# A change to a kernel

A Trainium2 kernel in raw Bass. Each change is traced through the code before it is run; then its result is given, and at the end why.

## The inputs

The reference program's inputs, by name, type and shape:

~~~text
x: float32 [8, 256, 256]
condB_tauraws: float32 [8]
cond_256: float32 [8, 64]
condB_bn2: float32 [8]
cond_1024: float32 [8, 256]
itok_B_0_2: int32 [8]
itok_B_0_6: int32 [8]
itok_B_0_63: int32 [8]
L0_cond_tau_ctx: float32 []
L0_cond_Wg: float32 [256, 512]
L0_cond_bg: float32 [256]
L0_cond_Wn1: float32 [64, 256]
L0_cond_bn1: float32 [64]
L0_cond_Wsoma: float32 [256, 256]
L0_cond_bsoma: float32 [256]
L0_cond_Wtemp: float32 [256, 256]
L0_cond_btemp: float32 [256]
L0_cond_Wout: float32 [256, 256]
L0_cond_gamma: float32 [256]
L0_cond_beta: float32 [256]
L0_attn_in_proj_w: float32 [256, 1056]
L0_attn_conv_k: float32 [4, 1, 1056]
L0_attn_conv_b: float32 [1056]
L0_attn_theta: float32 [1, 1, 32, 16, 1]
L0_attn_decay_slopes: float32 [28]
L0_attn_anchor_slopes: float32 [4]
L0_attn_score_scale: float32 [32]
L0_attn_deriv_logits: float32 [3]
L0_attn_W_re: float32 [16, 16]
L0_attn_W_im: float32 [16, 16]
L0_attn_norm_scale: float32 [32]
L0_attn_out_proj_w: float32 [512, 256]
L0_cond2_W1: float32 [256, 64]
L0_cond2_b1: float32 [64]
L0_cond2_v: float32 [64]
L0_ffn_gate_w: float32 [256, 8]
L0_ffn_ew1: float32 [8, 256, 512]
L0_ffn_ew2: float32 [8, 256, 512]
L0_ffn_ew3: float32 [8, 512, 256]
L0_ffn_sw1: float32 [256, 512]
L0_ffn_sw2: float32 [256, 512]
L0_ffn_sw3: float32 [512, 256]
L1_cond_down_w: float32 [8, 256, 128]
L1_cond_down_b: float32 [8, 128]
L1_cond_up_w: float32 [8, 128, 256]
L1_cond_up_b: float32 [8, 256]
L1_cond_ln_g: float32 [8, 256]
L1_cond_ln_b: float32 [8, 256]
L1_attn_wq: float32 [256, 256]
L1_attn_wk: float32 [256, 256]
L1_attn_wv: float32 [256, 256]
L1_attn_wo: float32 [256, 256]
L1_attn_gq: float32 [256]
L1_attn_gk: float32 [256]
L1_attn_gv: float32 [256]
L1_attn_go: float32 [256]
L1_cond2_W: float32 [64, 256, 256]
L1_cond2_b: float32 [64, 256]
L1_ffn_weight: float32 [256, 256]
L1_ffn_bias: float32 [256]
~~~

## The kernel

This version passes the check below. Parts that the changes do not touch are left out, as marked.

~~~python
from contextlib import ExitStack
import concourse.bass as bass
import numpy as np
from concourse import mybir
F32 = mybir.dt.float32
BF16 = mybir.dt.bfloat16
F16 = mybir.dt.float16
I32 = mybir.dt.int32
ACT = mybir.ActivationFunctionType
ALU = mybir.AluOpType
AX = mybir.AxisListType
P = 128
B, S, D = 8, 256, 256
# ... lines 14 to 16 left out
NS = T // P
DC = D // P
# ... lines 19 to 24 left out
TAPS = 4
# ... lines 26 to 31 left out
NH, HD = 16, 16
# ... lines 33 to 38 left out
VEC_COLS = [("tau", 1 + ND), ("deriv", 3), ("bg", DC), ("btemp", DC), ("bsoma", DC), ("gamma", DC), ("beta", DC),
            ("bn1", 1), ("bn2", 1), ("blend", DC * ND), ("conv_k", TAPS * 9), ("conv_b", 9), ("theta", IC),
            ("slope", 1), ("score_scale", 1), ("norm_re", 1), ("norm_im", 1), ("b1", 1), ("fbias", DC),
            ("eps5", 1), ("eps6", 1), ("half_pi", 1), ("zero", 1)]
# ... lines 43 to 48 left out
WEIGHTS = {
    "w_g": (P, (2 * DC, D)), "w_n1": (P, (DC, HID)), "w_n2": (HID, (ND,)), "w_soma": (P, (DC, D)),
    "w_temp": (P, (DC, D)), "w_out": (P, (DC, D)), "w_in": (P, (DC, C_IN)), "w_re": (P, (P,)), "w_im": (P, (P,)),
    "w_proj": (P, (IC, D)), "w_1": (P, (DC, HID)), "v_col": (HID, (1,)), "w_route": (P, (DC, NE)),
}
CONSTS = {
    "ident": (P, (P,)), "ones": (P, (1,)), "head_sum": (P, (IC, HEADS_B)),
    "pool_count": (P, (3, 2)), "dist": (HEADS_B, (S,)), "head_sel": (HEADS_B, (IC, P)),
    "causal": (P, (P,)), "expert_no": (P, (NS, NE)),
}
EARLY = ["ident", "ones", "w_n1", "w_soma", "w_g", "w_n2", "dist", "w_temp", "w_out"]
MID = ["w_in", "head_sel", "head_sum", "w_re", "w_im", "w_proj", "w_1", "v_col", "pool_count", "w_route",
       "expert_no"]
# ... lines 62 to 68 stand in the diff
        self.sem, self.per_tile, self.before, self.given = sem, per_tile, before, 0
    def at(self, t, k, u=None):
        if u is None:
            return t * self.per_tile + (self.before + k)
        return t * (2 * self.per_tile) + (self.before + 2 * (k - 1) + u + 1)
def adaln_attention_ffn(nc, dram, out):
    with ExitStack() as ctx:
        def sb(name, shape, dt=F32):
            return ctx.enter_context(nc.sbuf_tensor(name, shape, dt))
        signals = []
        def signal(name, per_tile=1, before=0):
            signals.append((name, Signal(ctx.enter_context(nc.semaphore(name)), per_tile, before)))
            return signals[-1][1]
        def further(last, n, per_tile):
            signals.append((signals[0][0], Signal(last.sem, per_tile, last.before + n * last.per_tile)))
# ... lines 84 to 86 left out
        def col(name, k=0, p=P):
            at = VEC[name][0] + k
            return vecs[0:p, at:at + 1]
        expert_w = sb("expert_w", [P, EXPERTS, 2 * DC * FF + FC * D])
# ... lines 91 to 93 left out
        def down_weight(m, c):
            at = 2 * DC * FF + m * D + c * P
# ... lines 96 to 109 left out
        tern_vo = sb("tern_vo", [P, 2, DC, D], BF16)
        w_scale = sb("w_scale", [P, 8])
        qk_scale = sb("qk_scale", [P, 1])
        f8_w = sb("f8_w", [P, DC, D], BF16)
# ... lines 114 to 124 left out
        EXPERT = 2 * DC * FF + FC * D
        arena_b = spare[:, 5 * EXPERT:5 * EXPERT + UNITS * T]
        class Stream:
            def __init__(self, u, arena):
# ... lines 129 to 132 left out
                def rows(a, n=2):
                    return unit(a, n).rearrange("p (s d) -> p s d", s=NS)
                self.unit, self.chunk, self.rows = unit, chunks, rows
# ... lines 136 to 140 left out
                self.scaled = [chunks(6, 2), chunks(8, 2)]
# ... lines 142 to 144 left out
                self.temporal, self.cond_rows = chunks(2, 2), rows(4)
# ... lines 146 to 157 left out
                self.x1_rows, self.pooled, self.pooled_rows = rows(9), chunks(20, 2), rows(11)
                self.picked = [rows(5), rows(7)] if u else \
                    [spare[:, 13 * 1024 + k * 1024:][:, 0:1024].rearrange("p (s d) -> p s d", s=NS) for k in (0, 1)]
                self.bottle, self.adapt_y = unit(2), rows(3)
                self.attn_in, self.scaled_in = rows(5), rows(7)
                self.int_rows = unit(9).bitcast(BF16).rearrange("p (s d) -> p s d", s=NS)
                self.int_tt = unit(10).bitcast(BF16).rearrange("p (c n) -> p c n", c=DC)
                self.q_t, self.k_t, self.v_rows = chunks(11, 4), chunks(15, 4), rows(19)
# ... lines 166 to 169 left out
                self.head_out, self.yscale_b = rows(9), unit(3)
                self.y_rows = unit(11).bitcast(BF16).rearrange("p (s d) -> p s d", s=NS)
# ... lines 172 to 186 left out
            def sm(self, at, n, p=P):
                return self.small[0:p, at:at + n]
# ... lines 189 to 198 left out
        streams = [Stream(0, arena_a), Stream(1, arena_b)]
        A = streams[0]
        sm = A.sm
# ... lines 202 to 207 left out
        zeros = spare[:, 5 * EXPERT + UNITS * T:5 * EXPERT + UNITS * T + D]
        pooled_in, x1_in = [A.chunk(0, 2), A.chunk(2, 2)], [A.chunk(4, 2), A.chunk(6, 2)]
        rows_in = [A.rows(8), A.rows(10)]
# ... lines 211 to 218 left out
        rows_dram = nc.dram_tensor("rows_scratch", (TILES, P, NS, D), F32).ap()
        slot_in_dram = nc.dram_tensor("slot_in_scratch", (SLOTS, P, D), F32).ap()
        slot_out_dram = nc.dram_tensor("slot_out_scratch", (SLOTS, P, D), F32).ap()
# ... lines 222 to 234 left out
        dve_chain_1 = signal("dve_chain_1", CHAIN["dve_1"])
        act_chain_1 = signal("act_chain_1", CHAIN["act_1"])
# ... lines 237 to 337 left out
        pe_picked_t = signal("pe_picked_t")
        x2_whole = signal("x2_whole")
        dve_chain_3 = further(dve_chain_1, PAIRS, CHAIN["dve_3"])
        act_chain_3 = further(act_chain_1, PAIRS, CHAIN["act_3"])
        NG = 12 * BT
        pe_bottle = signal("pe_bottle")
        bottle_ready = signal("bottle_ready")
        pe_adapt = signal("pe_adapt")
        adapt_stats = further(cond_stats, TILES, 1)
# ... lines 347 to 352 stand in the diff
        pe_scale = signal("pe_scale", 2)
        diag_ready = signal("diag_ready", 2)
        scale_ready = signal("scale_ready", 2)
        pe_q = signal("pe_q")
        q_ready = signal("q_ready")
        pe_k = signal("pe_k")
        k_ready = signal("k_ready")
        pe_v = signal("pe_v")
        v_ready = signal("v_ready")
# ... lines 362 to 377 left out
        class Group:
            def __init__(self, n):
# ... lines 380 to 384 left out
                self.first, self.last = k in (0, 4), k in (3, 11)
# ... lines 386 to 393 left out
        def _(sp):
            def load(name, dst, sig):
                sp.dma_start(dst, dram[name]).then_inc(sig.sem, 16)
            def fetch(dst, src, t, sig):
                sp.dma_start(dst, src[bass.ds(t, 1)].rearrange("a p c n -> (a p) c n")).then_inc(sig.sem, 16)
            def keep(dst, t, src, sig):
                sp.dma_start(dst[bass.ds(t, 1)].rearrange("a p c n -> (a p) c n"), src).then_inc(sig.sem, 16)
# ... lines 401 to 414 left out
            sp.dma_start(slot_in_dram.rearrange("n p d -> p n d"),
                         zeros[:, None, :].broadcast_to([P, SLOTS, D])).then_inc(slots_zeroed.sem, 16)
# ... lines 417 to 460 left out
            with sp.Fori(0, PAIRS) as t:
                for u in (0, 1):
# ... lines 463 to 467 left out
                    for b in range(BT):
                        if b:
                            who = sp.value_load(ids_row[0:1, bass.ds(first + b, 1)])
                        def own(dst, name, pattern, to=None):
                            src = dram[name][bass.ds(who, 1)].rearrange(pattern)
                            sp.dma_start(dst, src if to is None else src.broadcast_to(to)).then_inc(own_in[u].sem, 16)
# ... lines 474 to 477 left out
                        own(s.adapt_rows[:, 0, b, :], "ln_g", "a b d -> (a b) d", [P, D])
                        own(s.adapt_rows[:, 1, b, :], "ln_b", "a b d -> (a b) d", [P, D])
# ... lines 480 to 488 left out
        def _(pool):
# ... lines 490 to 508 left out
            for t in range(TILES):
# ... lines 510 to 514 left out
                for c in range(2):
                    for k in range(NS):
                        at = bass.IndirectOffsetOnAxis(ap=slots[:, c, t * NS + k:t * NS + k + 1], axis=0)
                        nc.gpsimd.indirect_dma_start(streams[u].picked[c][:, k, :], None, slot_out_rows, at,
                                                     bounds_check=SLOTS * P - 1).then_inc(gathered[u].sem, 16)
        @block.scalar
        def _(act):
# ... lines 522 to 528 left out
            setup(a(sm(0, 1, HEADS_B), col("slope", 0, HEADS_B), ACT.Abs))
            setup(a(sm(1, 1, HEADS_B), sm(0, 1, HEADS_B), ACT.Exp, scale=-1.0))
# ... lines 531 to 534 left out
            setup(a(time_w[:, :], time_w[:, :], ACT.Exp, scale=slope[:, 0:1]))
            chain = act_chain_1
            def step(t, ins, sig=None):
                sig = sig or chain
                sig.given += 1
                ins.then_inc(sig.sem, 1)
                act.wait_ge(sig.sem, t * period(sig) + (sig.before + sig.given))
            def condition(t):
                for u, s in enumerate(streams):
                    act.wait_ge(pe_soma.sem, pe_soma.at(t, 1, u))
                    step(t, a(s.h1, s.bank(0, p=HID), ACT.Gelu, bias=col("bn1", 0, HID)), h1_ready)
                    step(t, a(s.soma[:, 0, :], s.bank(1), ACT.Gelu, bias=col("bsoma", 0)))
                    step(t, a(s.soma[:, 1, :], s.bank(2), ACT.Gelu, bias=col("bsoma", 1)), soma_ready)
                for u, s in enumerate(streams):
                    act.wait_ge(pe_gate.sem, pe_gate.at(t, 1, u))
                    step(t, a(s.gate_t[:, 0, :], s.bank(3), ACT.Tanh, bias=half_b[:, 0:1], scale=0.5))
                    step(t, a(s.gate_t[:, 1, :], s.bank(0), ACT.Tanh, bias=half_b[:, 1:2], scale=0.5), gate_tanh)
                for u, s in enumerate(streams):
                    act.wait_ge(pe_mod.sem, pe_mod.at(t, 1, u))
                    step(t, a(s.mod, s.bank(1, p=ND), ACT.Tanh, bias=half_b[0:ND, 4:5], scale=0.5), mod_tanh)
# ... lines 555 to 557 left out
                for u, s in enumerate(streams):
                    act.wait_ge(pe_temp.sem, pe_temp.at(t, 1, u))
                    step(t, a(s.gate_t[:, 0, :], s.bank(2), ACT.Tanh, bias=half_b[:, 2:3], scale=0.5))
                    step(t, a(s.gate_t[:, 1, :], s.bank(3), ACT.Tanh, bias=half_b[:, 3:4], scale=0.5), temp_tanh)
                for u, s in enumerate(streams):
                    act.wait_ge(cond_stats.sem, cond_stats.at(t, 1, u))
                    step(t, a(s.sm(0, NS), s.stat_var, ACT.Sqrt, bias=col("eps5"), scale=0.25), cond_std)
                for u, s in enumerate(streams):
                    act.wait_ge(pe_cond_t.sem, pe_cond_t.at(t, 1, u))
                    step(t, a(s.cond[:, 0, :], s.bank(2), ACT.Identity, bias=col("beta", 0), scale=col("gamma", 0)))
                    step(t, a(s.cond[:, 1, :], s.bank(3), ACT.Identity, bias=col("beta", 1), scale=col("gamma", 1)),
                         cond_ready)
            def z_out(t, s, bank, which, chunk, copied, p=P):
                step(t, a(s.conv[which][0:p, :], s.bank(bank, p=p), ACT.Identity,
                          bias=col("conv_b", chunk, p), scale=col("conv_k", TAPS * chunk + TAPS - 1, p)))
                step(t, a(s.zpad[0:p, which, :, TAPS - 1:], s.bank(bank, p=p).rearrange("p (b n) -> p b n", b=BT),
                          ACT.Copy), copied)
            def scan_attention(t):
# ... lines 576 to 587 left out
                for c in range(IC):
                    for u, s in enumerate(streams):
                        act.wait_ge(val_ready.sem, val_ready.at(t, c + 1, u))
                        step(t, a(s.turns, s.conv[0], ACT.Identity, bias=col("zero"), scale=theta_turns[:, c:c + 1]))
                        step(t, a(s.phi, s.conv[0], ACT.Identity, bias=col("zero"), scale=col("theta", c)), phi_ready)
                    for u, s in enumerate(streams):
                        act.wait_ge(gconv_ready.sem, gconv_ready.at(t, c + 1, u))
                        step(t, a(s.gtanh, s.conv[1], ACT.Tanh, scale=0.5), gtanh_ready)
                    for u, s in enumerate(streams):
                        act.wait_ge(angle_ready.sem, angle_ready.at(t, c + 1, u))
                        step(t, a(s.turns, s.conv[0], ACT.Identity, bias=deriv[:, 1:2], scale=deriv[:, 3:4]), linear_ready)
                    for u, s in enumerate(streams):
# ... lines 600 to 603 left out
                        step(t, a(s.cos_t, s.angle, ACT.Sin, bias=col("half_pi"), scale=-1.0), trig_ready)
# ... lines 605 to 614 left out
                for u, s in enumerate(streams):
                    act.wait_ge(pe_sq.sem, pe_sq.at(t, IC, u))
                    step(t, a(s.rms_b, s.bank(3, p=HEADS_B), ACT.Sqrt, bias=col("eps5", 0, HEADS_B)), rms_sqrt)
            def pool_prompt(t):
                for u, s in enumerate(streams):
# ... lines 620 to 622 left out
                    step(t, a(s.score_h, s.bank(0, p=HID), ACT.Tanh, bias=col("b1", 0, HID)), score_hid)
                for u, s in enumerate(streams):
                    act.wait_ge(score_max.sem, score_max.at(t, 1, u))
                    for g in range(4):
                        step(t, a(s.pool_w[:, g, :], s.masked[:, g, :], ACT.Exp, bias=s.sm(8 + g, 1),
# ... lines 628 to 640 left out
            def shared_expert(t):
                for n in range(2 * FC):
                    act.wait_ge(pe_up.sem, pe_up.at(t, n + 1))
                    step(t, a(act_h[n % 2], psum[:, 3 + n % 2, :], ACT.Tanh, scale=0.5), h_tanh)
            def slot_tanh_of(i, k):
                q = k % 2
                act.wait_ge(pe_slot_h.sem, pe_slot_h.at(i, k + 1))
                a(slot_h[q], psum[:, q, :], ACT.Tanh, scale=0.5).then_inc(slot_tanh.sem, 1)
            def slot_out_of(i, k):
                q = k % 2
                act.wait_ge(pe_slot_g_t.sem, pe_slot_g_t.at(i, k + 1))
                a(slot_g_t[q], psum[:, 4, :].rearrange("p (c n) -> p c n", c=FC), ACT.Copy).then_inc(slot_g_t_ready.sem, 1)
                act.wait_ge(pe_slot_out.sem, pe_slot_out.at(i, k + 1))
                act.wait_ge(slot_stored[q].sem, slot_stored[q].at(i, 0))
                a(slot_out[:, q, :], psum[:, 6, 0:D], ACT.Copy).then_inc(slot_out_ready.sem, 1)
# ... lines 656 to 670 stand in the diff
                step(t, a(s.sm(204, NS), s.sm(200, NS), ACT.Sqrt, bias=col("eps6"), scale=1.0 / D), done)
            def attention(t):
                for u, s in enumerate(streams):
# ... lines 674 to 679 stand in the diff
                    for u, s in enumerate(streams):
                        if g == 0:
                            act.wait_ge(pe_q.sem, pe_q.at(t, 1, u))
                            step(t, a(s.q_t, s.bank(0, 4), ACT.Copy), q_ready)
                        if g == 1:
                            act.wait_ge(pe_scale.sem, pe_scale.at(t, 1, u))
                            step(t, a(s.kscale_b, s.bank(2), ACT.Copy), scale_ready)
                def probs_out(n, u, s):
                    g = group(n)
                    act.wait_ge(row_max.sem, row_max.at(t, n + 1, u))
                    if n >= 2:
                        act.wait_ge(pe_probs_t.sem, pe_probs_t.at(t, n - 1, u))
                    for j, head in enumerate(g.heads):
                        cols = slice(j * g.width, (j + 1) * g.width)
                        step(t, a(s.probs[n % 2][:, cols], s.bank(n % 2)[:, cols], ACT.Exp,
                                  bias=s.sm(320 + g.s * NH + head, 1), scale=s.sm(216 + g.s, 1),
                                  accum_out=s.sm(384 + g.s * NH + head, 1)), probs_ready if j == len(g.heads) - 1 else None)
                for n in range(NG + 1):
                    if n < NG:
                        for u, s in enumerate(streams):
                            probs_out(n, u, s)
                    if n and group(n - 1).last:
                        for u, s in enumerate(streams):
                            act.wait_ge(pe_heads.sem, pe_heads.at(t, n, u))
                            step(t, a(s.heads_t, s.bank(3), ACT.Copy), heads_t_ready)
                for u, s in enumerate(streams):
# ... lines 706 to 711 stand in the diff
                    step(t, a(s.yscale_b, s.bank(2), ACT.Copy), scale_ready)
            def last_ffn(t):
                for u, s in enumerate(streams):
                    act.wait_ge(pe_f8.sem, pe_f8.at(t, 1, u))
                    step(t, a(s.half_t, s.bank(2, 2), ACT.Copy), half_ready)
            with act.Fori(0, PAIRS) as t:
                condition(t)
                scan_attention(t)
                pool_prompt(t)
            with act.Fori(0, PAIRS) as t:
                shared_expert(t)
            slot_tanh_of(0, 0)
            with act.Fori(0, SLOT_PAIRS - 1) as i:
                for k in (1, 2):
                    slot_tanh_of(i, k)
                    slot_out_of(i, k - 1)
            slot_tanh_of(SLOT_PAIRS - 1, 1)
            slot_out_of(SLOT_PAIRS - 1, 0)
# ... lines 730 to 736 stand in the diff
        def _(dve):
            v = nc.vector
            def setup(ins):
                setup_dve.given += 1
                ins.then_inc(setup_dve.sem, 1)
                dve.wait_ge(setup_dve.sem, setup_dve.given)
            def round_to_even(dst, src):
                return v.tensor_scalar(dst, src, MAGIC, MAGIC, ALU.add, ALU.subtract)
            dve.wait_ge(loads["early"].sem, 16 * N_EARLY)
# ... lines 746 to 748 left out
            setup(v.tensor_tensor(blend[:, :, :], raw_blend, sm(20, DC)[:, :, None].broadcast_to([P, DC, ND]), ALU.subtract))
# ... lines 750 to 755 left out
            setup(v.tensor_scalar(half_b[0:ND, 2 * DC:2 * DC + 1], col("bn2", 0, ND), 0.5, None, ALU.mult))
# ... lines 757 to 768 left out
            setup(v.tensor_scalar(r, col("slope", 0, HEADS_B), 0.0, None, ALU.max))
# ... lines 770 to 776 left out
            setup(v.tensor_tensor(blend[:, :, :], blend[:, :, :], sm(20, DC)[:, :, None].broadcast_to([P, DC, ND]),
# ... lines 778 to 784 left out
            setup(v.tensor_scalar(w["w_re"][:, :], w["w_re"][:, :], col("norm_re"), 0.5, ALU.mult, ALU.mult))
            setup(v.tensor_scalar(w["w_im"][:, :], w["w_im"][:, :], col("norm_im"), 0.5, ALU.mult, ALU.mult))
# ... lines 787 to 795 left out
            setup(v.tensor_copy(causal_a[:, :].rearrange("p (k n) -> p k n", k=4),
                                w["causal"][:, None, :].broadcast_to([P, 4, P])))
# ... lines 798 to 801 left out
            setup(v.tensor_scalar(w_scale[:, 0:4], psum[:, 0, 0:4], 1.0 / (D * D), 1e-5, ALU.mult, ALU.max))
# ... lines 803 to 815 left out
            def float8_values(run, val, tmp, dst):
# ... lines 817 to 820 left out
                run(v.tensor_tensor(dst, val, tmp, ALU.subtract))
            float8_values(setup, raw_f8, f8_tmp, f8_w[:, :, :].rearrange("p c d -> p (c d)"))
            chain = dve_chain_1
            def step(t, ins, sig=None, wait=True):
                sig = sig or chain
                sig.given += 1
                ins.then_inc(sig.sem, 1)
                at = (sig.sem, t * period(sig) + (sig.before + sig.given))
                if wait:
                    dve.wait_ge(*at)
                return at
            def averages(t, dst, src, decay_col, last):
                for c in range(DC):
                    for b in range(BT):
                        tokens = slice(b * S, (b + 1) * S)
                        end = (c, b) == (DC - 1, BT - 1)
                        step(t, v.tensor_tensor_scan(dst[:, c, tokens], decay_col.broadcast_to([P, S]), src[:, c, tokens],
                                                     0.0, ALU.mult, ALU.add), last if end else None, wait=end)
            def row_stats(t, s, rows, last):
                for k in range(NS):
                    step(t, v.bn_stats(s.sm(32 + 6 * k, 6), rows[:, k, :]), wait=k == NS - 1)
                step(t, v.memset(s.sm(620, 1), 0.0), wait=False)
                for k in range(NS):
                    end = k == NS - 1
                    step(t, v.bn_aggr(s.sm(24 + 2 * k, 2), s.sm(32 + 6 * k, 6)), last if end else None, wait=end)
            def condition(t):
# ... lines 847 to 855 left out
                for d in range(ND):
                    for u, s in enumerate(streams):
                        dve.wait_ge(pe_mod_rows.sem, pe_mod_rows.at(t, d + 1, u))
                        for c in range(DC):
                            step(t, v.scalar_tensor_tensor(s.scaled[d % 2][:, c, :], s.gated[:, c, :], blend[:, c, d:d + 1],
# ... lines 861 to 863 left out
                        averages(t, s.trace[d % 2], s.scaled[d % 2], decay[:, 1 + d:2 + d], trace_ready)
# ... lines 865 to 878 left out
            def tap(t, s, which, chunk, p, j, last):
                acc = s.conv[which][0:p, :].rearrange("p (b n) -> p b n", b=BT)
                return step(t, v.scalar_tensor_tensor(acc, s.zpad[0:p, which, :, j:j + S],
                                                      col("conv_k", TAPS * chunk + j, p), acc, ALU.mult, ALU.add),
                            last if j == TAPS - 2 else None, wait=False)
            def scan_attention(t):
# ... lines 885 to 893 left out
                for u, s in enumerate(streams):
                    raw = s.conv[0][0:HEADS_B, :]
                    dve.wait_ge(*done[u])
                    done[u] = step(t, v.tensor_scalar(raw, raw, col("score_scale", 0, HEADS_B), 20.0, ALU.mult, ALU.min),
# ... lines 898 to 902 left out
                for u, s in enumerate(streams):
                    dve.wait_ge(p_exp.sem, p_exp.at(t, 1, u))
                    by_batch = s.p_t.rearrange("p (b n) -> p b n", b=BT)
                    step(t, v.tensor_tensor(by_batch, by_batch, time_w[:, None, :].broadcast_to([HEADS_B, BT, S]), ALU.mult))
                    for b in range(BT):
                        tokens = slice(b * S, (b + 1) * S)
                        step(t, v.tensor_tensor_scan(s.inv_den[:, tokens], one[0:HEADS_B, :].broadcast_to([HEADS_B, S]),
# ... lines 910 to 912 left out
                def convolutions(c):
                    for u, s in enumerate(streams):
                        done = [None, None]
                        dve.wait_ge(val_copied.sem, val_copied.at(t, c + 1, u))
                        for j in range(TAPS - 1):
                            for which, chunk, last in ((0, c, val_ready), (1, IC + c, gconv_ready)):
# ... lines 919 to 922 left out
                                done[which] = tap(t, s, which, chunk, P, j, last)
                convolutions(0)
                for c in range(IC):
                    done = [None, None]
                    for u, s in enumerate(streams):
                        dve.wait_ge(phi_ready.sem, phi_ready.at(t, c + 1, u))
                        done[u] = step(t, round_to_even(s.turns, s.turns), wait=False)
# ... lines 930 to 948 left out
                    for u, s in enumerate(streams):
# ... lines 950 to 954 left out
                        for mean, part, at in ((s.mean_re, s.cos_t, weighed[0]), (s.mean_im, s.sin_t, weighed[1])):
                            dve.wait_ge(*at)
                            for b in range(BT):
                                tokens = slice(b * S, (b + 1) * S)
                                at = step(t, v.tensor_tensor_scan(mean[:, tokens], one.broadcast_to([P, S]), part[:, tokens],
# ... lines 960 to 979 left out
            def pool_prompt(t):
# ... lines 981 to 990 left out
                for u, s in enumerate(streams):
                    dve.wait_ge(pe_score.sem, pe_score.at(t, 1, u))
                    for b in range(BT):
                        dst = s.masked[:, 2 * b:2 * b + 2, :]
                        for k in range(3):
                            src = s.bank(1)[:, b * S:(b + 1) * S][:, None, :].broadcast_to([P, 2, S]) if k == 0 else dst
                            step(t, v.scalar_tensor_tensor(dst, pool_mask[:, k, :, :], s.sm(600 + 3 * b + k, 1), src,
# ... lines 998 to 1006 left out
            def route(t):
                number = w["expert_no"][:, :, :]
                top1, top2, which, e2, w1, w2 = 164, 168, 172, 160, 176, 180
                for u, s in enumerate(streams):
                    def cols(at):
                        return s.sm(at, NS * NE).rearrange("p (s e) -> p s e", s=NS)
                    def wide(at):
                        return s.sm(at, NS)[:, :, None].broadcast_to([P, NS, NE])
# ... lines 1015 to 1017 left out
                    for top, onehot in ((top1, first), (top2, second)):
                        step(t, v.tensor_reduce(out=s.sm(top, NS), in_=score, axis=AX.X, op=ALU.max))
                        step(t, v.tensor_tensor(tmp, score, wide(top), ALU.is_lt))
# ... lines 1021 to 1023 left out
                        if top == top1:
# ... lines 1025 to 1036 left out
            def order():
# ... lines 1038 to 1050 left out
                one = w["ones"][:, 0:1].broadcast_to([P, N])
# ... lines 1052 to 1054 left out
                sort(round_to_even(blocks, blocks))
# ... lines 1056 to 1062 left out
                sort(v.tensor_tensor(cols(run), cols(run), shift[:, :, None].broadcast_to([P, NE, BLOCKS]), ALU.add))
# ... lines 1064 to 1070 left out
                sort(v.tensor_tensor(ended, slot_block,
                                     end[0:1, None, 0:NE - 1].broadcast_to([1, SLOTS, NE - 1]), ALU.is_ge))
# ... lines 1073 to 1088 left out
            def slot_gate(i, k):
                q = k % 2
                dve.wait_ge(slot_tanh.sem, slot_tanh.at(i, k + 1))
                v.scalar_tensor_tensor(slot_h[q], slot_h[q], 1.0, psum[:, q, :], ALU.add, ALU.mult) \
                    .then_inc(slot_h_ready.sem, 1)
                dve.wait_ge(slot_h_ready.sem, slot_h_ready.at(i, k + 1))
                dve.wait_ge(pe_slot_u.sem, pe_slot_u.at(i, k + 1))
                v.scalar_tensor_tensor(slot_g[q], slot_h[q], 0.5, psum[:, 2 + q, :], ALU.mult, ALU.mult) \
                    .then_inc(slot_g_ready.sem, 1)
            def slot_tokens(i, k):
# ... lines 1099 to 1109 stand in the diff
                            row, share, end = s.picked[0][:, k, :], s.sm(608 + NS * c + k, 1), k == NS - 1
                            if c == 0:
                                step(t, v.tensor_scalar(row, row, share, None, ALU.mult), wait=end)
                            else:
                                step(t, v.scalar_tensor_tensor(row, s.picked[1][:, k, :], share, row, ALU.mult, ALU.add),
                                     picked_sum if end else None, wait=end)
# ... lines 1116 to 1126 stand in the diff
                        step(t, v.tensor_scalar(s.attn_in[:, k, :], s.token_banks(1)[:, k, :], s.stat[:, k, 0:1],
                                                s.sm(4 + k, 1), ALU.subtract, ALU.mult), wait=k == NS - 1)
                    dve.wait_ge(own_in[u].sem, own_in[u].at(t, 8 * BT * 16))
                    for k, op in ((0, ALU.mult), (1, ALU.add)):
                        for b in range(BT):
# ... lines 1132 to 1138 stand in the diff
                step(t, v.tensor_reduce(out=top, in_=s.scaled_in, axis=AX.X, op=ALU.max, apply_absolute_value=True))
# ... lines 1140 to 1148 stand in the diff
                    step(t, v.tensor_scalar(s.row_diag[:, k, :], w["ident"][:, :], s.sm(at + k, 1), None, ALU.mult),
                         last if end else None, wait=end)
            def attention(t):
                dve.wait_ge(g_rows_in.sem, 16)
                for g in range(3):
                    for u, s in enumerate(streams):
# ... lines 1155 to 1163 stand in the diff
                        if g == 1:
# ... lines 1165 to 1170 stand in the diff
                    dve.wait_ge(out_stored[u].sem, out_stored[u].at(t, 0))
                    step(t, v.tensor_tensor(s.k_t, s.bank(0, 4), s.kscale_b[:, None, :].broadcast_to([P, 4, T]), ALU.mult),
                         k_ready)
                for u, s in enumerate(streams):
                    dve.wait_ge(pe_v.sem, pe_v.at(t, 1, u))
                    for k in range(NS):
                        end = k == NS - 1
                        step(t, v.tensor_scalar(s.v_rows[:, k, :], s.token_banks(2)[:, k, :], s.sm(232 + k, 1), None,
                                                ALU.mult), v_ready if end else None, wait=end)
# ... lines 1180 to 1194 left out
                def quotients(n, u, s):
                    g = group(n)
                    if g.last:
# ... lines 1198 to 1200 left out
                        for odd in (0, 1):
                            two = s.bank(2).rearrange("p (g x) -> p g x", g=NH // 2)[:, :, odd * 48:odd * 48 + HD]
                            out = s.head_out[:, g.s, :].rearrange("p (g o d) -> p g o d", g=NH // 2, o=2)[:, :, odd, :]
                            share = sums[:, odd:NH:2][:, :, None].broadcast_to([P, NH // 2, HD])
# ... lines 1205 to 1208 left out
                    for u, s in enumerate(streams):
                        if n + 1 < NG:
                            maxima(n + 1, u, s)
                        if n >= 2:
                            quotients(n - 2, u, s)
                    for u, s in enumerate(streams):
                        probs_t_out(n, u, s)
                for u, s in enumerate(streams):
                    quotients(NG - 1, u, s)
# ... lines 1218 to 1226 stand in the diff
                    step(t, v.tensor_tensor(s.f8_a[:, 0, :], s.bank(3), s.yscale_b, ALU.mult), wait=False)
                    step(t, v.tensor_tensor(s.f8_a[:, 1, :], s.bank(0), s.yscale_b, ALU.mult))
                    step(t, v.tensor_tensor(s.x, s.x, s.f8_a, ALU.add), x3_ready)
            def last_ffn(t):
                for u, s in enumerate(streams):
                    dve.wait_ge(pe_cat.sem, pe_cat.at(t, 1, u))
                    for c in range(DC):
                        for b in range(BT):
                            tokens = slice(b * S, (b + 1) * S)
# ... lines 1236 to 1242 left out
                for u, s in enumerate(streams):
                    dve.wait_ge(half_ready.sem, half_ready.at(t, 1, u))
                    for c in range(DC):
                        end = c == DC - 1
                        step(t, v.scalar_tensor_tensor(s.out_t[:, c, :], s.half_t[:, c, :], col("fbias", c), s.x[:, c, :],
# ... lines 1248 to 1254 left out
            with dve.Fori(0, PAIRS) as t:
                shared_expert(t)
            slot_tokens(0, 0)
            slot_gate(0, 0)
            slot_tokens(0, 1)
            with dve.Fori(0, SLOT_PAIRS - 1) as i:
                for k in (1, 2):
                    slot_gate(i, k)
                    slot_tokens(i, k + 1)
# ... lines 1264 to 1271 stand in the diff
        def _(pe):
            mm = nc.tensor.matmul
            def add_up(dst, pairs):
                for k, (lhs, rhs) in enumerate(pairs):
                    ins = mm(dst, lhs, rhs, start=k == 0, stop=k == len(pairs) - 1)
                return ins
            dve_sums = setup_dve
            pe.wait_ge(dve_sums.sem, DVE_SUMS)
            pe.wait_ge(loads["early"].sem, 16 * N_EARLY)
            mm(psum[:, 0, 0:4], w["ones"][:, 0:1].broadcast_to([P, P]), sm(44, 4), start=True, stop=True).then_inc(setup_pe.sem, 1)
            pe.wait_ge(setup_dve.sem, DVE_SUMS + 1)
            def condition(t):
# ... lines 1284 to 1301 left out
                def mod_rows(s, d):
                    mm(s.bank(2 + d % 2), w["ident"][0:ND, d:d + 1].broadcast_to([ND, P]), s.mod,
# ... lines 1304 to 1384 left out
            def pool_prompt(t):
# ... lines 1386 to 1394 left out
                for u, s in enumerate(streams):
                    pe.wait_ge(score_hid.sem, score_hid.at(t, 1, u))
                    mm(s.bank(1), w["v_col"][:, 0:1].broadcast_to([HID, P]), s.score_h, start=True, stop=True) \
# ... lines 1398 to 1427 left out
            def order():
# ... lines 1429 to 1431 left out
                for bank, what in ((0, earlier), (1, w["ones"][:, 0:1].broadcast_to([P, P]))):
# ... lines 1433 to 1470 left out
            def slot_down(i, k):
                expert = pe.value_load(slot_expert[0:1, bass.ds(i * 2 + k, 1)])
                pe.wait_ge(slot_out_ready.sem, slot_out_ready.at(i, k))
                pe.wait_ge(slot_g_t_ready.sem, slot_g_t_ready.at(i, k + 1))
                add_up(psum[:, 6, 0:D],
                       [(slot_g_t[k % 2][:, m, :], routed_weight(expert, 2 * DC * FF + m * D, D)) for m in range(FC)]) \
                    .then_inc(pe_slot_out.sem, 1)
            def slot_step(i, k, last=False):
                slot_up(i, k, 0, pe_slot_h)
                slot_turn_g(i, k - 1)
                slot_up(i, k, 1, pe_slot_u)
# ... lines 1482 to 1489 stand in the diff
                        for k in range(NS):
# ... lines 1491 to 1505 stand in the diff
                        dst = s.token_banks(1)[:, k, :]
                        for c in range(DC):
                            mm(dst[:, c * P:(c + 1) * P], s.x[:, c, tokens], w["ident"][:, :], start=c == 0, stop=False,
                               skip_group_check=True)
                        mm(dst, w["ones"][0:1, 0:1].broadcast_to([1, P]), s.adapt_bu[:, k // 2, :], start=False, stop=False,
                           skip_group_check=True)
                        ins = mm(dst, s.bottle[:, tokens], s.adapt_up[:, k // 2, :], start=False, stop=True,
                                 skip_group_check=True)
                    ins.then_inc(pe_adapt.sem, 1)
            def integers_t(s, rows):
                for c in range(DC):
                    for k in range(NS):
                        ins = nc.tensor.transpose(s.bank_b(c, 1)[:, 0, k * P:(k + 1) * P], rows[:, k, c * P:(c + 1) * P],
                                                  ident_b[:, :])
                return ins
            def attention(t):
                for g in range(3):
                    for u, s in enumerate(streams):
                        pe.wait_ge(int_ready.sem, int_ready.at(t, g + 1, u))
# ... lines 1525 to 1528 left out
                        integers_t(s, s.int_rows).then_inc(pe_int_t.sem, 1)
                        if g == 1:
                            pe.wait_ge(diag_ready.sem, diag_ready.at(t, 1, u))
                            mm(s.bank(2), w["ones"][:, 0:1].broadcast_to([P, P]), s.row_diag.rearrange("p s q -> p (s q)"),
# ... lines 1533 to 1564 left out
                def transposed(n, u, s):
# ... lines 1566 to 1568 left out
                    if n >= 2 and group(n - 2).last:
# ... lines 1570 to 1587 left out
                def heads_rows(n, u, s):
                    g = group(n)
                    if g.last:
# ... lines 1591 to 1612 left out
                for u, s in enumerate(streams):
                    pe.wait_ge(int_ready.sem, int_ready.at(t, 4, u))
                    integers_t(s, s.y_rows).then_inc(pe_int_t.sem, 1)
                    pe.wait_ge(diag_ready.sem, diag_ready.at(t, 2, u))
                    mm(s.bank(2), w["ones"][:, 0:1].broadcast_to([P, P]), s.row_diag.rearrange("p s q -> p (s q)"),
# ... lines 1618 to 1646 left out
            pe.wait_ge(sort_dve.sem, ORDER_STEPS)
            pe.wait_ge(x2_ready.sem, x2_ready.at(PAIRS, 0))
            slot_turn(0, 0)
            slot_up(0, 0, 0, pe_slot_h)
            slot_up(0, 0, 1, pe_slot_u)
            slot_turn(0, 1)
            with pe.Fori(0, SLOT_PAIRS - 1) as i:
                for k in (1, 2):
                    slot_step(i, k)
            slot_step(SLOT_PAIRS - 1, 1, last=True)
# ... lines 1657 to 1664 stand in the diff
            per = period(s)
            if s.given and per and per != s.given: print("BAD", name, per, s.given)
def setup_arrays(inputs):
    f = {n: np.asarray(a) for n, a in inputs.items()}
    def rows(a, k):
        return a.reshape(k, P, -1).transpose(1, 0, 2)
    def lhs(a, k):
        return rows(a.T, k)
    vecs = np.zeros((P, NVEC), np.float32)
    def put(name, a):
        at, n = VEC[name]
# ... lines 1676 to 1679 left out
    put("tau", np.broadcast_to(np.concatenate([f["L0_cond_tau_ctx"].reshape(1), f["condB_tauraws"]]), (P, 1 + ND)))
    put("deriv", np.broadcast_to(f["L0_attn_deriv_logits"], (P, 3)))
# ... lines 1682 to 1699 left out
    for name, value in (("eps5", 1e-5), ("eps6", 1e-6), ("half_pi", np.pi / 2), ("zero", 0.0)):
# ... lines 1701 to 1707 left out
    a = {
# ... lines 1709 to 1711 left out
        "w_out": lhs(f["L0_cond_Wout"], DC), "w_in": rows(f["L0_attn_in_proj_w"], DC),
        "w_re": block_diagonal(f["L0_attn_W_re"]), "w_im": block_diagonal(f["L0_attn_W_im"]),
        "w_proj": rows(f["L0_attn_out_proj_w"], IC), "w_1": rows(f["L0_cond2_W1"], DC),
        "v_col": f["L0_cond2_v"].reshape(HID, 1),
        "w_route": rows(f["L0_ffn_gate_w"], DC),
        "qkvo": np.stack([lhs(f["L1_attn_" + n], DC) for n in ("wq", "wk", "wv", "wo")], 1),
        "w_f8": lhs(f["L1_ffn_weight"], DC),
        "g_rows": np.broadcast_to(np.stack([f["L1_attn_" + n] for n in ("gq", "gk", "gv", "go")]), (P, 4, D)),
        "ids_row": np.concatenate([f["itok_B_0_6"], f["itok_B_0_63"]]).reshape(1, 2 * B),
        "kind_ids": np.broadcast_to(f["itok_B_0_2"], (P, B)),
        "down_w": f["L1_cond_down_w"].reshape(8, DC, P, P).transpose(0, 2, 1, 3),
        "down_b": f["L1_cond_down_b"].reshape(8, P, 1),
        "up_w": f["L1_cond_up_w"], "up_b": f["L1_cond_up_b"].reshape(8, 1, D),
        "ln_g": f["L1_cond_ln_g"].reshape(8, 1, D), "ln_b": f["L1_cond_ln_b"].reshape(8, 1, D),
        "cat_w": f["L1_cond2_W"].reshape(64, DC, P, D).transpose(0, 2, 1, 3),
# ... lines 1727 to 1732 left out
    down = down.reshape(EXPERTS, FC, P, D).transpose(0, 2, 1, 3).reshape(EXPERTS, P, -1)
# ... lines 1734 to 1750 left out
    a["slot_block"] = np.broadcast_to(np.arange(SLOTS, dtype=np.float32)[:, None], (SLOTS, NE - 1))[None]
    a["expert_no"] = np.broadcast_to(np.arange(NE, dtype=np.float32), (P, NS, NE))
    return {n: np.ascontiguousarray(v) for n, v in a.items()}
def kernel(**inputs):
# ... lines 1755 to 1764 left out
    return y.transpose(0, 3, 2, 1).reshape(B, S, D)
~~~

## The check

Each version is built for the chip and then run in the instruction-level simulator with its race detector on. The run must end, and the outputs must be finite and agree with the reference within bounds. A version can fail by a data race, a semaphore race, a deadlock, NaN or inf, wrong values, a read of memory that it has not written, or a refusal by the build. The simulator fills memory that was never written with NaN and refuses most reads of bytes that still belong to an earlier tile.

## Change 1, to the kernel above

~~~diff
--- before.py
+++ after.py
@@ -62,7 +62,7 @@
 N_EARLY, N_MID = len(EARLY) + 1, len(MID) + 1
 DVE_MAXIMA, DVE_SLOPES, DVE_SUMS = 4, 23, 44
 SLOT_STEPS, ORDER_STEPS = 20, 24
-CHAIN = {"dve_1": 326, "act_1": 64, "dve_3": 220, "act_3": 98}
+CHAIN = {"dve_1": 326, "act_1": 64, "dve_3": 204, "act_3": 98}
 PAIRS = TILES // 2
 class Signal:
     def __init__(self, sem, per_tile, before):
@@ -347,6 +347,8 @@
         adapt_std = further(cond_std, TILES, 1)
         adapt_ready = signal("adapt_ready")
         rms_in = signal("rms_in", 2)
+        amax_ready = signal("amax_ready", 4)
+        scaled_ready = signal("scaled_ready", 4)
         int_ready = signal("int_ready", 4)
         pe_int_t = signal("pe_int_t", 4)
         int_t = signal("int_t", 4)
@@ -656,15 +658,21 @@
                 act.wait_ge(slot_out_ready.sem, slot_out_ready.at(i, k + 1))
                 act.dma_start(slot_out_dram[bass.ds(i * 2 + k, 1)].rearrange("a p d -> (a p) d"), slot_out[:, q, :]) \
                     .then_inc(slot_stored[q].sem, 16)
-            def adapter(t):
-                for u, s in enumerate(streams):
+            def adapter(t, us):
+                for u, s in us:
                     act.wait_ge(pe_bottle.sem, pe_bottle.at(t, 1, u))
                     for b in range(BT):
                         step(t, a(s.bottle[:, b * S:(b + 1) * S], s.bank(0)[:, b * S:(b + 1) * S], ACT.Relu,
                                   bias=s.adapt_bd[:, b:b + 1]), bottle_ready if b else None)
-                for u, s in enumerate(streams):
+                for u, s in us:
                     act.wait_ge(adapt_stats.sem, adapt_stats.at(t, 1, u))
                     step(t, a(s.sm(0, NS), s.stat_var, ACT.Sqrt, bias=col("eps5")), adapt_std)
+            def scaled(t, u, s, g):
+                act.wait_ge(amax_ready.sem, amax_ready.at(t, g + 1, u))
+                for k in range(NS):
+                    ins = a(s.scaled_in[:, k, :], s.scaled_in[:, k, :], ACT.Identity, bias=col("zero"), scale=s.sm(212 + k, 1))
+                    if k == NS - 1:
+                        step(t, ins, scaled_ready)
             def mean_square(t, s, rows, scratch, done):
                 for k in range(NS):
                     step(t, a(scratch[:, k, :], rows[:, k, :], ACT.Square, accum_out=s.sm(200 + k, 1)))
@@ -674,6 +682,8 @@
                     act.wait_ge(adapt_ready.sem, adapt_ready.at(t, 1, u))
                     mean_square(t, s, s.attn_in, s.adapt_y, rms_in)
                 for g in range(3):
+                    for u, s in enumerate(streams):
+                        scaled(t, u, s, g)
                     for u, s in enumerate(streams):
                         act.wait_ge(pe_int_t.sem, pe_int_t.at(t, g + 1, u))
                         step(t, a(s.int_tt, s.bank_b(0, 2), ACT.Copy), int_t)
@@ -706,6 +716,8 @@
                     act.wait_ge(heads_ready.sem, heads_ready.at(t, 2 * BT, u))
                     mean_square(t, s, s.head_out, s.scaled_in, rms_in)
                 for u, s in enumerate(streams):
+                    scaled(t, u, s, 3)
+                for u, s in enumerate(streams):
                     act.wait_ge(pe_int_t.sem, pe_int_t.at(t, 4, u))
                     step(t, a(s.y_tt, s.bank_b(0, 2), ACT.Copy), int_t)
                     act.wait_ge(pe_scale.sem, pe_scale.at(t, 2, u))
@@ -730,7 +742,8 @@
             slot_out_of(SLOT_PAIRS - 1, 1)
             chain = act_chain_3
             with act.Fori(0, PAIRS) as t:
-                adapter(t)
+                for us in ([(0, streams[0])], [(1, streams[1])]):
+                    adapter(t, us)
                 attention(t)
                 last_ffn(t)
         @block.vector
@@ -1099,11 +1112,11 @@
                 dve.wait_ge(pe_slot_t.sem, pe_slot_t.at(i, k + 1))
                 v.tensor_copy(slot_t[:, k % 2, :, :], psum[:, 5, 0:D].rearrange("p (c n) -> p c n", c=DC)) \
                     .then_inc(slot_t_ready.sem, 1)
-            def picked(t):
-                for u, s in enumerate(streams):
+            def picked(t, us):
+                for u, s in us:
                     at = bass.ds((t * 2 + u) * NS, NS)
                     step(t, v.tensor_copy(s.sm(608, 2 * NS).rearrange("p (c s) -> p c s", c=2), shares[:, :, at]))
-                for u, s in enumerate(streams):
+                for u, s in us:
                     dve.wait_ge(gathered[u].sem, gathered[u].at(t, 2 * NS * 16))
                     for c in range(2):
                         for k in range(NS):
@@ -1116,11 +1129,11 @@
                     dve.wait_ge(pe_picked_t.sem, pe_picked_t.at(t, 1, u))
                     dve.wait_ge(x2_in[u].sem, x2_in[u].at(t, 16))
                     step(t, v.tensor_tensor(s.x, s.x, s.bank(0, 2), ALU.add), x2_whole)
-            def adapter(t):
-                for u, s in enumerate(streams):
+            def adapter(t, us):
+                for u, s in us:
                     dve.wait_ge(pe_adapt.sem, pe_adapt.at(t, 1, u))
                     row_stats(t, s, s.token_banks(1), adapt_stats)
-                for u, s in enumerate(streams):
+                for u, s in us:
                     dve.wait_ge(adapt_std.sem, adapt_std.at(t, 1, u))
                     step(t, v.reciprocal(s.sm(4, NS), s.sm(0, NS)))
                     for k in range(NS):
@@ -1132,7 +1145,7 @@
                             mine = s.attn_in[:, 2 * b:2 * b + 2, :]
                             row = s.adapt_rows[:, k, b, :][:, None, :].broadcast_to([P, 2, D])
                             step(t, v.tensor_tensor(mine, mine, row, op), adapt_ready if (b, k) == (1, 1) else None)
-            def to_integers(t, s, rows, g, dst, scale_at, last):
+            def token_scales(t, s, rows, g, scale_at):
                 row = g_rows[:, g, :][:, None, :].broadcast_to([P, NS, D])
                 step(t, v.tensor_tensor(s.scaled_in, rows, row, ALU.mult))
                 top, scale, r = s.sm(212, NS), s.sm(scale_at, NS), s.sm(208, NS)
@@ -1140,9 +1153,10 @@
                 step(t, v.tensor_tensor(top, top, r, ALU.mult))
                 step(t, v.tensor_scalar(scale, top, 1e-5, 1.0 / 127, ALU.max, ALU.mult))
                 step(t, v.reciprocal(top, scale))
-                step(t, v.tensor_tensor(top, top, r, ALU.mult))
-                step(t, v.tensor_tensor(s.scaled_in, s.scaled_in, top[:, :, None].broadcast_to([P, NS, D]), ALU.mult))
-                step(t, round_to_even(dst, s.scaled_in), last)
+                step(t, v.tensor_tensor(top, top, r, ALU.mult), amax_ready)
+            def to_integers(t, u, s, g, dst):
+                dve.wait_ge(scaled_ready.sem, scaled_ready.at(t, g + 1, u))
+                step(t, round_to_even(dst, s.scaled_in), int_ready)
             def diagonals(t, s, at, last):
                 for k in range(NS):
                     end = k == NS - 1
@@ -1155,9 +1169,7 @@
                         if g == 0:
                             dve.wait_ge(rms_in.sem, rms_in.at(t, 1, u))
                             step(t, v.reciprocal(s.sm(208, NS), s.sm(204, NS)))
-                        else:
-                            dve.wait_ge(pe_int_t.sem, pe_int_t.at(t, g, u))
-                        to_integers(t, s, s.attn_in, g, s.int_rows, 224 + 4 * g, int_ready)
+                        token_scales(t, s, s.attn_in, g, 224 + 4 * g)
                         if g == 0:
                             step(t, v.tensor_scalar(s.sm(216, NS), s.sm(224, NS), qk_scale[:, 0:1], None, ALU.mult))
                             step(t, v.tensor_scalar(s.sm(220, NS), s.sm(216, NS), -1.0, None, ALU.mult))
@@ -1165,6 +1177,10 @@
                             diagonals(t, s, 228, diag_ready)
                         if g == 2:
                             step(t, v.tensor_scalar(s.sm(232, NS), s.sm(232, NS), w_scale[:, 2:3], None, ALU.mult))
+                    for u, s in enumerate(streams):
+                        if g:
+                            dve.wait_ge(pe_int_t.sem, pe_int_t.at(t, g, u))
+                        to_integers(t, u, s, g, s.int_rows)
                 for u, s in enumerate(streams):
                     dve.wait_ge(pe_k.sem, pe_k.at(t, 1, u))
                     dve.wait_ge(scale_ready.sem, scale_ready.at(t, 1, u))
@@ -1218,9 +1234,11 @@
                 for u, s in enumerate(streams):
                     dve.wait_ge(rms_in.sem, rms_in.at(t, 2, u))
                     step(t, v.reciprocal(s.sm(208, NS), s.sm(204, NS)))
-                    to_integers(t, s, s.head_out, 3, s.y_rows, 236, int_ready)
+                    token_scales(t, s, s.head_out, 3, 236)
                     step(t, v.tensor_scalar(s.sm(236, NS), s.sm(236, NS), w_scale[:, 3:4], None, ALU.mult))
                     diagonals(t, s, 236, diag_ready)
+                for u, s in enumerate(streams):
+                    to_integers(t, u, s, 3, s.y_rows)
                 for u, s in enumerate(streams):
                     dve.wait_ge(scale_ready.sem, scale_ready.at(t, 2, u))
                     dve.wait_ge(pe_o.sem, pe_o.at(t, 1, u))
@@ -1264,8 +1282,9 @@
             slot_gate(SLOT_PAIRS - 1, 1)
             chain = dve_chain_3
             with dve.Fori(0, PAIRS) as t:
-                picked(t)
-                adapter(t)
+                for us in ([(0, streams[0])], [(1, streams[1])]):
+                    picked(t, us)
+                    adapter(t, us)
                 attention(t)
                 last_ffn(t)
         @block.tensor
@@ -1482,8 +1501,8 @@
                 if not last:
                     slot_turn(i, k + 1)
                 slot_down(i, k - 1)
-            def picked(t):
-                for u, s in enumerate(streams):
+            def picked(t, us):
+                for u, s in us:
                     pe.wait_ge(out_ready.sem, out_ready.at(t, 0, u))
                     pe.wait_ge(picked_sum.sem, picked_sum.at(t, 1, u))
                     for c in range(DC):
@@ -1491,15 +1510,15 @@
                             ins = nc.tensor.transpose(s.bank(c)[:, k * P:(k + 1) * P],
                                                       s.picked[0][:, k, c * P:(c + 1) * P], w["ident"][:, :])
                     ins.then_inc(pe_picked_t.sem, 1)
-            def adapter(t):
-                for u, s in enumerate(streams):
+            def adapter(t, us):
+                for u, s in us:
                     pe.wait_ge(x2_whole.sem, x2_whole.at(t, 1, u))
                     pe.wait_ge(own_in[u].sem, own_in[u].at(t, 8 * BT * 16))
                     for b in range(BT):
                         tokens = slice(b * S, (b + 1) * S)
                         ins = add_up(s.bank(0)[:, tokens], [(s.adapt_down[:, b, c, :], s.x[:, c, tokens]) for c in range(DC)])
                     ins.then_inc(pe_bottle.sem, 1)
-                for u, s in enumerate(streams):
+                for u, s in us:
                     pe.wait_ge(bottle_ready.sem, bottle_ready.at(t, 1, u))
                     for k in range(NS):
                         tokens = slice(k * P, (k + 1) * P)
@@ -1657,8 +1676,9 @@
             slot_turn_g(SLOT_PAIRS - 1, 1)
             slot_down(SLOT_PAIRS - 1, 1)
             with pe.Fori(0, PAIRS) as t:
-                picked(t)
-                adapter(t)
+                for us in ([(0, streams[0])], [(1, streams[1])]):
+                    picked(t, us)
+                    adapter(t, us)
                 attention(t)
                 last_ffn(t)
         for name, s in signals:
~~~

### Trace

**Step 1. Hunks in order.**
- `CHAIN["dve_3"]` goes from 220 to 204; `act_3` stays 98.
- Two new semaphores, `amax_ready` and `scaled_ready`, each with `per_tile` 4.
- ACT `adapter(t, us)` runs over a given list of streams. A new `scaled` multiplies `scaled_in` in place by `sm(212 + k)`.
- ACT `attention` calls `scaled` at the head of each `g` and before the fourth `pe_int_t` wait.
- ACT, DVE and PE main loops run the picked/adapter phase for stream 0, then for stream 1.
- DVE `to_integers` is split into `token_scales` (ends in `amax_ready`) and `to_integers` (waits `scaled_ready`, rounds, increments `int_ready`).
- DVE `attention` runs both `token_scales` before both `to_integers`; the `pe_int_t` wait moves, and `diagonals` now precedes the rounding. The tail with `g = 3` is treated alike.

**Step 2. Chain counts.** Does 204 agree with the code? Each old `to_integers` put the final `top * r` and the `scaled_in` multiply on the chain, and the round on `int_ready`. Now `top * r` goes to `amax_ready` and the multiply is gone, so two chain steps leave per call. There are 4 calls for each of 2 streams: 8 × 2 = 16, and 220 − 16 = 204. On ACT, `scaled` calls `step` only for `k == NS - 1`, with `scaled_ready`; the other three activations carry no increment, so 98 stands. The adapter loops issue as many steps as before, only reordered.

**Step 3. Values of the new semaphores.** `at(t, g+1, u)` is 8t + 2g + u + 1. For t = 0, DVE increments `amax_ready` as g0u0, g0u1, g1u0, and so on up to g3u1: 1, 2, 3, ..., 8. ACT waits in the same order, and `scaled_ready` rises in that order too. For t = 1 the values run 9 to 16. Each semaphore is given 8 per pair, matching 2 × 4, as `int_ready` with the same declaration does. One engine increments each, in order, and `step` waits for its own value, so no other increment can meet a wait early.

**Step 4. Three ACT instructions without increments.** DVE waits only for the fourth. Are the slices `k = 0..2` landed? The four activations sit on one engine; the Trainium skill's PSUM page calls the ScalarE queue strict FIFO and says engine-attached updates fire on instruction completion. The four write disjoint rows of `scaled_in` and none reads another's output, so there is no ACT read-after-write among them. The printed code relies on the same kind of ordering on DVE: in `averages`, all but the last scan have `wait=False` and consumers see `trace_ready`. The last activation therefore covers the first three.

**Step 5. Operands of `scaled`.** `s.scaled_in[:, k, :]` is [128, 256] fp32 in SBUF, `col("zero")` is [128, 1], and `s.sm(212 + k, 1)` is [128, 1]. NS is 4, so 212 to 215 are the four columns of `top`. ScalarE computes `func(scale * in + bias)` as one fma; with bias 0 it equals the single-rounded product that DVE made before. The rounding to integers sees the same values.

**Step 6. Data hazards on `scaled_in` and `sm(212)`.** Writers in one `g`: DVE multiply, ACT scaling after `amax_ready`, DVE round reading after `scaled_ready`. The next `token_scales` for the same stream is issued after DVE waited for its `int_ready` step, so the round is complete and ACT's reads of 212..215 ended before `scaled_ready`. Between `amax_ready` and the round, DVE touches `sm` 216, 220, 224, 228 and 232 (236 for `g = 3`) plus `row_diag`, and then the other stream's own buffers. For `g = 3`, ACT `mean_square` uses `scaled_in` as scratch, after `heads_ready`, long after the third round; DVE then waits `rms_in.at(t, 2, u)`. No unordered pair appears.

**Step 7. Moved `pe_int_t` wait.** It guards `int_rows`, which PE transposes read. `token_scales` no longer waits for it; does it write `int_rows`? It writes `scaled_in` (units 7 and 8) and small columns; `int_rows` is unit 9. The wait stands directly before `to_integers`, which writes `int_rows`. The guard still precedes the write.

**Step 8. Earlier `diagonals`.** At g = 1, `row_diag` is now written before the wait for the g = 0 transposes. Its placement is left out. PE reads `row_diag` after transposing the g = 1 `int_rows`, and the old code wrote it after those integers, so it cannot lie on `int_rows`. The old g = 2 multiply into `scaled_in` had no wait for the `row_diag` matmul, so it cannot lie there either; `attn_in` is still needed for g = 2. What the removed wait protected is only `int_rows`. Nothing printed makes the earlier write collide.

**Step 9. Cycle in attention?** Trip g = 0: DVE amax for both streams; ACT scales both; DVE rounds; PE transposes; ACT copies `int_tt`; PE makes q; ACT copies q. DVE meanwhile makes amax for g = 1 and diagonals, then waits `pe_int_t.at(t, 1, u)`, which needs only g = 0 rounds. It then waits `scaled_ready` for g = 1, which ACT reaches after the q copies; those need no DVE work of g = 1.
Trip g = 1: ACT scales, copies `int_tt`, waits `pe_scale`; PE needs `diag_ready`, given before the rounds. Trip g = 2: ACT `scaled` needs amax g = 2, which DVE issues after the g = 1 rounds. DVE then rounds and makes `k_t`, needing `pe_k` and `scale_ready`, both fed by ACT's finished g = 1 trip. ACT's wait for the third `pe_int_t` comes after its g = 2 scaling, so even a PE wait on `k_ready` is served. PE lines 1533 to 1564 are left out.
At g = 3, ACT finishes both `mean_square` calls, which need only `heads_ready`, before `scaled`; DVE waits `rms_in`, then gives amax. No loop closes.

**Step 10. Per-stream adapter.** Stream 0: DVE `picked_sum`, PE `pe_picked_t`, DVE `x2_whole`, PE `pe_bottle`, ACT `bottle_ready`, PE `pe_adapt`, DVE `adapt_stats`, ACT `adapt_std`, DVE `adapt_ready`. Each engine's program follows that order and needs nothing of stream 1. Stream 1 repeats it. Every shared semaphore still gets u = 0 before u = 1, so the values of `at(t, 1, u)` keep their meaning. Columns, arenas and banks are taken through `s`. For stream 1, `attn_in` is `picked[0]`; it is overwritten after `pe_adapt`, which follows that stream's transposes. The SP waits at lines 463 to 467 are left out.

**Step 11. Weighing.** The riskiest new access is ACT's in-place write of `scaled_in` between two DVE accesses. It is closed by `act.wait_ge(amax_ready.sem, amax_ready.at(t, g + 1, u))` before it and `dve.wait_ge(scaled_ready.sem, scaled_ready.at(t, g + 1, u))` after it. The remaining doubt lies in unseen lines: the place of `row_diag`, the PE bank waits and the semaphore total. The forecast is that the version passes.

Verdict before the run: it passes the check (chance of passing: 88 in 100).

### Result

The version passed the check.

## Why change 1 passed

A near version deadlocked:

~~~text
DeadlockException: Deadlock detected!
simulate(): machine quiescent with 22 timeline(s) still parked — deadlock:
  Core 0: DVE waits for an instruction of its own.
  The program has branches, so an instruction said to be still to come may never run.
  Core 0: DVE is stuck at I-7380 (FusedRegOps, just before kernel.py:1125): dve_chain_1
~~~

From that version to this one:

~~~diff
--- before.py
+++ after.py
@@ -63,5 +63,5 @@
 DVE_MAXIMA, DVE_SLOPES, DVE_SUMS = 4, 23, 44
 SLOT_STEPS, ORDER_STEPS = 20, 24
-CHAIN = {"dve_1": 326, "act_1": 64, "dve_3": 220, "act_3": 98}
+CHAIN = {"dve_1": 326, "act_1": 64, "dve_3": 204, "act_3": 98}
 PAIRS = TILES // 2
 class Signal:
~~~

The place most easily broken is the DVE chain count. `step` waits for `t * period(sig) + (sig.before + sig.given)`, so the period must equal the increments one trip really gives. The change removes two chain steps per call: the `scaled_in` multiply goes to ACT, and the last `top * r` now increments `amax_ready`. Four calls on each of two streams remove 16, and 220 − 16 = 204, the new `"dve_3": 204`.

The near version differs only in keeping 220. Trip t = 0 runs, because its term is zero. At t = 1 the first chain step, the `tensor_copy` in `picked`, waits for base + 220 + 1, while only 204 + 1 increments have been made. DVE alone feeds `dve_chain_1` here (`further` reuses the semaphore), so it waits for itself, as the message says: "DVE waits for an instruction of its own", on `dve_chain_1`. The message does not name the trip; t = 1 and that step are likely. The rule comes from the code, the deadlock from the message.

The new ACT access is held by `amax_ready` before and `scaled_ready` after. `act_3` stays 98, since `scaled` steps only on `scaled_ready`.

The trace in hindsight. Step 2 decided it: its 8 × 2 = 16 and 220 − 16 = 204 recount correctly, and the near run confirms that 220 does not fit. Step 3's values 1 to 8 and 9 to 16 recount too. Step 4 infers completion of three increment-free activations from a strict FIFO queue, which the page states as queue order; the pass shows no reported race, and the chip is not run. Step 5 leaves out that the Trainium skill gives Identity a 1 ULP table budget; the check's bounds held. Steps 8, 9 and 10 lean on left-out lines for `row_diag`, the PE waits and the SP waits; the pass settles those for the simulator only.

To carry over. When a change moves steps off a semaphore whose waits use trip × period, recount the increments per trip on that semaphore and compare with the constant; a period too large leaves the engine waiting for itself from the second trip.
